# A change to a kernel

A Trainium2 kernel in raw Bass. Each change is traced through the code before it is run; then its result is given, and at the end why.

## The inputs

The reference program's inputs, by name, type and shape:

~~~text
x: float32 [4, 1024, 256]
ctx_1024: float32 [4, 77, 256]
L0_attn_in_proj_w: float32 [768, 256]
L0_attn_in_proj_b: float32 [768]
L0_attn_out_proj_w: float32 [256, 256]
L0_attn_out_proj_b: float32 [256]
L0_xattn_ln_gamma: float32 [256]
L0_xattn_ln_beta: float32 [256]
L0_xattn_w_q: float32 [256, 1024]
L0_xattn_w_kv: float32 [256, 2048]
L0_xattn_w_out: float32 [1024, 256]
L0_xattn_b_out: float32 [256]
L0_xattn_gate: float32 [1]
L0_ffn_w_gate: float32 [768, 256]
L0_ffn_w_up: float32 [768, 256]
L0_ffn_w_down: float32 [256, 768]
L1_attn_decay: float32 [16]
L1_attn_Wq: float32 [256, 256]
L1_attn_Wv: float32 [256, 256]
L1_attn_Wg: float32 [256, 256]
L1_attn_Wo: float32 [256, 256]
L1_attn_ln_gamma: float32 [256]
L1_attn_ln_beta: float32 [256]
L1_ffn_w_gate: float32 [704, 256]
L1_ffn_w_up: float32 [704, 256]
L1_ffn_w_down: float32 [256, 704]
~~~

## The kernel

This version passes the check below. Parts that the changes do not touch are left out, as marked.

~~~python
from contextlib import ExitStack, contextmanager
import concourse.bass as bass
from concourse import mybir
F32 = mybir.dt.float32
BF16 = mybir.dt.bfloat16
I32 = mybir.dt.int32
ALU = mybir.AluOpType
ACT = mybir.ActivationFunctionType
AX = mybir.AxisListType
RMAX = bass.bass_isa.ReduceOp.max
P = 128
B, S, D = 4, 1024, 256
CH = D // P
# ... lines 14 to 26 left out
KV = 77
# ... lines 28 to 32 left out
def semaphores(nc, prefix=""):
    held = []
    def sem(name):
        held.append(nc.alloc_semaphore(prefix + name))
        return held[-1]
    yield sem
    nc.clear_and_free_semaphores(held)
    nc.all_engine_barrier()
class Steps:
    def __init__(self, engine, sem, per=0, turn=0):
        self.engine, self.sem, self.per, self.base, self.k = engine, sem, per, turn * per, 0
    def then(self, ins):
        self.did(ins)
        self.after()
    def did(self, ins):
        self.k += 1
        ins.then_inc(self.sem, 1)
    def after(self):
        self.engine.wait_ge(self.sem, self.base + self.k)
    def end(self):
        assert self.k == self.per, (self.k, self.per)
# ... lines 54 to 59 left out
PIECES = ([(0, (0, 1, 2, 3), 0, 128, 128), (1, (0, 1), 0, 256, 256), (1, (2, 3), 0, 256, 256)]
# ... lines 61 to 101 left out
JOBS = FIRST_JOBS + [j for G in range(GROUPS) for j in [job_at(G, k) for k in range(NS)] if j] + LAST_JOBS
# ... lines 103 to 114 left out
        sem = ctx.enter_context(semaphores(nc))
        sb = lambda n, s, d=F32: ctx.enter_context(nc.sbuf_tensor(n, s, d))
        in_loaded, out_loaded, bias_loaded, made, turned, kept, ordered = (sem(n) for n in (
            "c_in_loaded", "c_out_loaded", "c_bias_loaded", "c_made", "c_turned", "c_kept", "c_ordered"))
        bias = sb("bias", [6, P])
# ... lines 120 to 124 left out
            def _(sp):
                sp.dma_start(w_in[:], A["L0_attn_in_proj_w"].rearrange("(m p) c -> p m c", p=P)).then_inc(in_loaded, 16)
                sp.dma_start(w_out[:], A["L0_attn_out_proj_w"].rearrange("(m p) c -> p m c", p=P)).then_inc(out_loaded, 16)
                sp.dma_start(env.X[:, 0:TB, :], A["x"][0].rearrange("(t p) c -> p t c", p=P)).then_inc(env.x_loaded[0], 16)
                sp.dma_start(env.b_out[:], A["L0_attn_out_proj_b"].partition_broadcast(P)).then_inc(env.b_out_loaded, 16)
                for b in range(1, B):
                    sp.dma_start(env.X[:, TB * b:TB * b + TB, :], A["x"][b].rearrange("(t p) c -> p t c", p=P)).then_inc(env.x_loaded[b], 16)
            @block.scalar
            def _(act):
                act.dma_start(bias[:], A["L0_attn_in_proj_b"].rearrange("(m p) -> m p", p=P)).then_inc(bias_loaded, 16)
# ... lines 135 to 185 left out
        sem = ctx.enter_context(semaphores(nc))
        sb = lambda n, s, d=F32: ctx.enter_context(nc.sbuf_tensor(n, s, d))
# ... lines 188 to 191 left out
        part = [sb(f"part{k}", [P, 2, S], BF16) for k in range(3)]
# ... lines 193 to 206 left out
        banks = env.banks
# ... lines 208 to 664 left out
def stage_cross_weights(nc, env, A):
    with ExitStack() as ctx:
        sem = ctx.enter_context(semaphores(nc))
        sb = lambda n, s, d=F32: ctx.enter_context(nc.sbuf_tensor(n, s, d))
        CK = B * KV
        room = env.XT[:].rearrange("p c n -> p (c n)")
# ... lines 671 to 677 left out
        cT = sb("cT", [P, CH, CK])
# ... lines 679 to 681 left out
        loaded, done, tanhed, bo_done, bo_out, vw_in = (sem(n) for n in (
            "w_loaded", "w_done", "w_tanhed", "w_bo_done", "w_bo_out", "w_vw_in"))
        vw_out = [sem(f"w_vw_out{k}") for k in range(4)]
        kept = [sem("w_kept_dve"), sem("w_kept_act")]
        ps = env.banks
        vw_d = nc.dram_tensor("vw_d", [B, HK + 1, D], F32, kind="Internal").ap()
        JOBS = ([("ctx", c) for c in range(CH)] + [("wq", m) for m in range(0, 8, 2)] + [("kv", m) for m in range(16)]
                + [("g", (h, c)) for h in range(HX) for c in range(CH)] + [("vw", (h, b)) for h in range(HX) for b in range(0, B, 2)])
        first = {kind: min(n for n, j in enumerate(JOBS) if j[0] == kind) for kind in ("kv", "g", "vw")}
# ... lines 691 to 743 left out
            def _(act):
                act.wait_ge(loaded, 128)
                act.activation(tanh_gate[:], gate[:], ACT.Tanh).then_inc(tanhed, 1)
                act.wait_ge(tanhed, 1)
                act.activation(bo[:], bo[:], ACT.Identity, scale=tanh_gate[0:1, :]).then_inc(bo_done, 1)
                keep(act, lambda o, i, s: act.activation(o, i, ACT.Identity, scale=s), 1)
            @block.vector
            def _(dve):
                keep(dve, lambda o, i, s: dve.tensor_scalar(o, i, s, None, ALU.mult), 0)
# ... lines 753 to 797 left out
def stage_cross_attention(nc, env, A):
    with ExitStack() as ctx:
        sem = ctx.enter_context(semaphores(nc))
        sb = lambda n, s, d=F32: ctx.enter_context(nc.sbuf_tensor(n, s, d))
# ... lines 802 to 817 left out
        ROUNDS = ((0, 4), (4, 8), (8, KC))
# ... lines 819 to 829 left out
        with nc.Block() as block:
            @block.sync
            def _(sp):
                env.f0_weights.load(sp, A)
# ... lines 834 to 932 left out
                def root(n, u, which, stat, out):
                    pool.wait_ge(stat, n + 1)
                    pool.tensor_tensor(var[:, u, which:which + 1], mv[:, u, which, 1:2], env.eps[:, 0:1], ALU.add).then_inc(vared[which], 1)
                    pool.wait_ge(vared[which], n + 1)
                    pool.tensor_tensor(rstd[:, u, which:which + 1], var[:, u, which:which + 1], env.mhalf[:, 0:1], ALU.pow).then_inc(out, 1)
# ... lines 938 to 941 left out
                def store(n, u):
                    pool.wait_ge(fin, n + 1)
                    pool.tensor_copy(env.X[:, tile(n), :], xo[:, u:u + 1, :]).then_inc(stored, 1)
# ... lines 945 to 955 left out
            def _(act):
                def exps(n, u):
                    for k, (h0, h1) in enumerate(BANK_HEADS):
# ... lines 959 to 964 left out
                        for h in range(h0, h1):
                            ins = act.activation(Pr[:, u, h * KV:(h + 1) * KV], psS[:, u, k, (h - h0) * KV:(h - h0 + 1) * KV], ACT.Exp,
                                                 bias=nmx[:, u, h:h + 1], accum_out=tot[:, u, h:h + 1])
                        ins.then_inc(exped, 1)
                def keep_inner(n, u):
# ... lines 970 to 972 left out
                    for c in range(CH):
                        ins = act.activation(xnT[:, u, c, :], psM[:, c * P:(c + 1) * P], ACT.Identity,
                                             scale=env.x_gb[:, 0, c:c + 1], bias=env.x_gb[:, 1, c:c + 1])
# ... lines 976 to 992 left out
            def _(pe):
# ... lines 994 to 1009 left out
                def turn(n, u, k):
# ... lines 1011 to 1020 left out
                    c0, c1 = ROUNDS[k]
# ... lines 1022 to 1064 left out
class Tail:
    def __init__(self, nc, ctx, sem, env, name, slots, psX, scale=None, turned=True, shifts=False, room=None):
        sb = lambda n, s, d=F32: ctx.enter_context(nc.sbuf_tensor(name + n, s, d))
        self.env, self.psX, self.scale, self.slots, self.is_turned = env, psX, scale, slots, turned
# ... lines 1069 to 1076 left out
        self.added, self.summed, self.stat, self.vared, self.rooted, self.fin, self.stored, self.xturned, self.xkept = (
            sem(f"t_{name}_{n}")
            for n in ("added", "summed", "stat", "vared", "rooted", "fin", "stored", "xturned", "xkept"))
    def add(self, dve, n, u, y, apart=False):
# ... lines 1081 to 1098 left out
    def root(self, pool, n, u):
        pool.wait_ge(self.stat, n + 1)
        pool.tensor_tensor(self.var[:, u:u + 1], self.mv[:, u, 1:2], self.env.eps[:, 0:1], ALU.add).then_inc(self.vared, 1)
        pool.wait_ge(self.vared, n + 1)
        pool.tensor_tensor(self.rstd[:, u:u + 1], self.var[:, u:u + 1], self.env.mhalf[:, 0:1], ALU.pow).then_inc(self.rooted, 1)
# ... lines 1104 to 1120 left out
        act.activation(x, r, ACT.Identity, scale=self.rstd[:, u:u + 1], bias=self.shift[:, u:u + 1]).then_inc(self.fin, 1)
    def store(self, pool, n, u):
        pool.wait_ge(self.fin, n + 1)
        pool.tensor_copy(self.env.X[:, bass.ds(n, 1), :], self.xo[:, u:u + 1, :]).then_inc(self.stored, 1)
# ... lines 1125 to 1138 left out
BLK = 512
NBLK = T // BLK
def stage_scale(nc, env, name, amax, unit, scale, factor):
    with ExitStack() as ctx:
        sem = ctx.enter_context(semaphores(nc, name))
        sb = lambda n, s, d=F32: ctx.enter_context(nc.sbuf_tensor(name + n, s, d))
        most, allmost, inv = sb("most", [P, 1]), sb("allmost", [P, 1]), sb("inv", [P, 1])
        row, wide = sb("row", [1, 1]), sb("wide", [1, P])
        reduced, turned, widened, spread, chain = sem("reduced"), sem("turned"), sem("widened"), sem("spread"), sem("chain")
# ... lines 1148 to 1168 left out
            def _(pe):
                pe.wait_ge(reduced, 1)
                pe.transpose(ROW, most[:], env.ident[:]).then_inc(turned, 1)
                pe.wait_ge(widened, 1)
                pe.transpose(BACK, wide[:], env.ident[0:1, 0:1]).then_inc(spread, 1)
class Ffn0Weights:
    def __init__(self, nc, ctx, env):
        self.W = env.room
        sem = ctx.enter_context(semaphores(nc, "f_"))
        self.nb = 6 * D // 32
        self.scale, self.inv = (ctx.enter_context(nc.sbuf_tensor("f_" + n, [P, 3 * self.nb], F32)) for n in ("scale", "inv"))
        self.loaded = [sem(f"loaded{k}") for k in range(3)]
        self.quantised = sem("quantised")
        self.steps = 0
    def load(self, sp, A):
        Wg, Wu = (self.W[:, k * 6 * D:(k + 1) * 6 * D].rearrange("p (m c) -> p m c", c=D) for k in range(2))
        Wd = self.W[:, 12 * D:18 * D].rearrange("p (m c) -> p m c", c=F0)
        sp.dma_start(Wg, A["L0_ffn_w_gate"].rearrange("(m p) c -> p m c", p=P)).then_inc(self.loaded[0], 16)
        sp.dma_start(Wu, A["L0_ffn_w_up"].rearrange("(m p) c -> p m c", p=P)).then_inc(self.loaded[1], 16)
        sp.dma_start(Wd, A["L0_ffn_w_down"].rearrange("(m p) c -> p m c", p=P)).then_inc(self.loaded[2], 16)
    def quantise(self, dve, n):
        if not 0 <= n < 24:
            return
        k, half, part = n // 8, n % 8 // 4, n % 4
# ... lines 1193 to 1219 left out
def stage_ffn0_weights(nc, env, unit_x, scale_x):
    with ExitStack() as ctx:
        sem = ctx.enter_context(semaphores(nc, "fw_"))
        sb = lambda n, s, d=F32: ctx.enter_context(nc.sbuf_tensor("fw_" + n, s, d))
        turned, kept, act_kept, free_again, reduced, spread, chain = (sem(n) for n in (
            "turned", "kept", "act_kept", "free_again", "reduced", "spread", "chain"))
        most, allmost = sb("most", [P, 1]), sb("allmost", [P, 1])
        W = env.room
        Wg, Wu = (W[:, k * 6 * D:(k + 1) * 6 * D].rearrange("p (m c) -> p m c", c=D) for k in range(2))
# ... lines 1229 to 1245 left out
            def _(pool):
                pool.wait_ge(reduced, 1)
                pool.partition_all_reduce(allmost[:], most[:], P, RMAX).then_inc(spread, 1)
            @block.scalar
            def _(act):
                for n in range(0, 9, 2):
                    act.wait_ge(turned, n + 1)
                    act.activation(copies[n], env.banks[:, n % 8, :], ACT.Copy).then_inc(free_again if n == 0 else act_kept, 1)
                act.wait_ge(act_kept, 4)
            @block.tensor
            def _(pe):
                for n, (src, m, c) in enumerate(turns):
                    if n == 32:
                        pe.wait_ge(free_again, 1)
                    mm = pe.transpose(env.banks[:, n // 4 % 8, (n % 4) * P:(n % 4 + 1) * P], src[:, m, c * P:(c + 1) * P], env.ident[:])
                    if n % 4 == 3:
                        mm.then_inc(turned, 1)
def stage_ffn0(nc, env, A):
    with ExitStack() as ctx:
        sem = ctx.enter_context(semaphores(nc, "f0_"))
        sb = lambda n, s, d=F32: ctx.enter_context(nc.sbuf_tensor(n, s, d))
        env.wguT, env.wdT = sb("wguT", [P, CH, 2, F0]), sb("wdT", [P, M0, D])
# ... lines 1268 to 1275 left out
        ps = env.banks
# ... lines 1277 to 1286 left out
        small = sb("f0_small", [P, 8])
# ... lines 1288 to 1295 left out
        with ExitStack() as inner, nc.Block() as block:
# ... lines 1297 to 1382 left out
            def _(pool):
                for j in range(UNITS):
                    pool.wait_ge(sig_int, j + 1)
                    pool.tensor_tensor(unit_of(j), unit_of(j), SG[:, j % 2, :, :], ALU.mult).then_inc(prod, 1)
            @block.scalar
            def _(act):
# ... lines 1389 to 1393 left out
                def scale(j):
# ... lines 1395 to 1422 left out
            def _(pe):
# ... lines 1424 to 1440 left out
                for b in range(NBLK):
                    for m in range(M0):
                        if b > 0:
                            pe.wait_ge(u_maxed, M0 * (b - 1) + m + 1)
                        else:
                            pe.wait_ge(g_kept, M0 * (NBLK - 1) + m + 1)
                        project(b, m, 1, u_done)
                for b in range(NBLK):
                    for m in range(M0):
                        if b > 0:
                            pe.wait_ge(v_int, M0 * (b - 1) + m + 1)
                        else:
                            pe.wait_ge(u_maxed, M0 * (NBLK - 1) + m + 1)
# ... lines 1454 to 1457 left out
        stage_scale(nc, env, "f0o_", most_h[:, :, 0:M0 // 2].rearrange("p b m -> p b m"), unit_o, s_o, f_o)
        o_step, o_int, y_done = sem("o_step"), sem("o_int"), sem("y_done")
        with ExitStack() as inner:
# ... lines 1461 to 1466 stand in the diff
                        dve.wait_ge(o_step, n + 1)
                        dve.tensor_scalar(OQ[:, u, :, :], OQ[:, u, :, :], MAGIC, None, ALU.subtract).then_inc(o_int, 1)
                    to_int(0, 0)
                    def step(n, u):
                        if before_end(n, 1):
                            to_int(n + 1, 1 - u)
                        if after_start(n, 1):
                            tail.finish(dve, n - 1, 1 - u, after_start(n, 3))
                        dve.wait_ge(y_done, n + 1)
                        tail.add(dve, n, u, ps[:, u, 0:D])
                    tiles(dve, step)
                    tail.finish(dve, NT - 1, 1)
                @block.gpsimd
                def _(pool):
                    def step(n, u):
                        tail.root(pool, n, u)
                        tail.store(pool, n, u)
                    tiles(pool, step)
                    pool.wait_ge(tail.stored, NT)
                @block.scalar
                def _(act):
                    def scale(n, u):
# ... lines 1489 to 1513 left out
def stage_product(nc, env, name, out, a, b, factor):
    with semaphores(nc, name) as sem, nc.Block() as block:
        multiplied = sem("multiplied")
        @block.vector
        def _(dve):
            if b is None:
                dve.tensor_scalar(out, a, factor, None, ALU.mult).then_inc(multiplied, 1)
            else:
                dve.tensor_tensor(out, a, b, ALU.mult).then_inc(multiplied, 1)
            dve.wait_ge(multiplied, 1)
CHUNKS = 19
W5 = -(-S // CHUNKS)
SLOTS = KV + CHUNKS
assert SLOTS % 2 == 0
GROUP = 32
LANES = B * GROUP
F1 = 704
M1 = -(-F1 // P)
LASTF = F1 - (M1 - 1) * P
HALF = F1 // 2
QB = 16
EXPONENT = 0x7F800000
# ... lines 1536 to 1550 stand in the diff
        z = sb("z", [P, 4, D])
        zg = sb("zg", [P, CH, BLK])
        st, mv = sb("st", [P, 4, 6]), sb("mv", [P, 4, 2])
# ... lines 1554 to 1560 stand in the diff
            sem(n) for n in names)
# ... lines 1562 to 1580 stand in the diff
                            mm = pe.transpose(ps[:, k, (CH * c + m) * P:(CH * c + m + 1) * P], W[:, m, k, c * P:(c + 1) * P], env.ident[:])
                    mm.then_inc(turned, 1)
            @block.vector
            def _(dve):
                for k in range(4):
                    dve.wait_ge(turned, k + 1)
                    dve.tensor_copy(WT[:, :, k, :], ps[:, k, :].rearrange("p (c n) -> p c n", c=CH)).then_inc(kept, 1)
                dve.wait_ge(kept, 4)
# ... lines 1589 to 1591 left out
        with nc.Block() as block:
            @block.sync
            def _(sp):
                sp.wait_ge(env.costs_set, 1)
# ... lines 1596 to 1601 stand in the diff
                    for m in range(CH):
                        dve.wait_ge(projected, 6 * n + m + 1)
# ... lines 1604 to 1606 left out
                        initial = state[:, m, BLK - 1:BLK] if half else 0.0
                        dve.tensor_tensor_scan(state[:, m, :], lam[:, m:m + 1].broadcast_to((P, BLK)), ps[:, m, :], initial,
                                               ALU.mult, ALU.add).then_inc(scanned, 1)
                    for m in range(CH):
                        dve.wait_ge(scanned, CH * n + m + 1)
                        dve.wait_ge(projected, 6 * n + 2 + m + 1)
                        dve.tensor_tensor(y[:, m, :], ps[:, 2 + m, :], state[:, m, :], ALU.mult).then_inc(y_done, 1)
                def inner(n):
# ... lines 1615 to 1624 left out
                    dve.wait_ge(rooted, n + 1)
                    for t in range(4):
                        dve.tensor_scalar(z[:, t, :], ps[:, 6 + t // 2, (t % 2) * D:(t % 2) * D + D], mv[:, t, 0:1], rstd[:, t:t + 1],
                                          ALU.subtract, ALU.mult).then_inc(z_done, 1)
                def gate(n):
# ... lines 1630 to 1641 stand in the diff
                            dve.wait_ge(o_done, 4 * n + t + 1)
                            tail.add(dve, 4 * n + t, t, ps[:, 6 + t // 2, (t % 2) * D:(t % 2) * D + D], apart=True)
                        if 0 <= t - 1 < 4:
                            tail.stats(dve, 4 * n + t - 1, t - 1)
                        if 0 <= t - 2 < 4:
                            tail.aggregate(dve, 4 * n + t - 2, t - 2)
                    dve.wait_ge(tail.xturned, 4 * n)
                    dve.wait_ge(tail.stored, 4 * n)
# ... lines 1650 to 1656 stand in the diff
                    pool.wait_ge(stats, 4 * n + 4)
                    pool.tensor_tensor(var[:], mv[:, :, 1], env.eps[:, 0:4], ALU.add).then_inc(vared, 1)
                    pool.wait_ge(vared, n + 1)
                    pool.tensor_tensor(rstd[:], var[:], env.mhalf[:, 0:4], ALU.pow).then_inc(rooted, 1)
                    for t in range(4):
                        tail.root(pool, 4 * n + t, t)
                    for t in range(4):
# ... lines 1664 to 1669 stand in the diff
            def _(act):
                def silus(n):
                    for m in range(CH):
# ... lines 1673 to 1692 stand in the diff
                    for k in which:
# ... lines 1694 to 1703 stand in the diff
                    for t in range(4):
                        if t == 0:
                            pe.wait_ge(tail.added, 4 * n)
                            pe.wait_ge(tail.xkept, 4 * n)
                        for c in range(CH):
                            mm = pe.transpose(ps[:, 6 + t // 2, (t % 2) * D + c * P:(t % 2) * D + (c + 1) * P], y[:, c, t * P:(t + 1) * P], env.ident[:])
# ... lines 1710 to 1713 left out
                    pe.wait_ge(z_done, 4 * n + 4)
                    for c in range(CH):
# ... lines 1716 to 1721 stand in the diff
                            mm = pe.matmul(ps[:, 6 + t // 2, (t % 2) * D:(t % 2) * D + D], zg[:, c, t * P:(t + 1) * P], WT[:, c, 3, :],
                                           start=c == 0, stop=c == CH - 1)
# ... lines 1724 to 1727 left out
                    pe.wait_ge(tail.added, 4 * n + 4)
                    for t in range(4):
                        pe.wait_ge(tail.fin, 4 * n + t + 1)
                        for c in range(CH):
# ... lines 1732 to 1841 stand in the diff
    return engine.tensor_scalar(magic, magic, 1.0, 1.5 * 2.0 ** 22, ALU.max, ALU.mult)
class Ffn1Weights:
    def __init__(self, nc, ctx, sem, env):
        sb = lambda n, s, d=F32: ctx.enter_context(nc.sbuf_tensor("g_" + n, s, d))
        self.env = env
        self.loaded, self.zeroed, self.quantised, self.turned, self.kept = (
            sem("w_" + n) for n in ("loaded", "zeroed", "quantised", "turned", "kept"))
        self.NB = (2 * M1 * D + 2 * F1) // QB
        self.W = sb("W", [P, self.NB * QB])
        self.magic = sb("magic", [P, self.NB * QB // 2])
        self.scale, self.inv = sb("scale", [P, self.NB]), sb("inv", [P, self.NB])
        self.gate, self.up = (self.W[:, k * M1 * D:(k + 1) * M1 * D].rearrange("p (m c) -> p m c", c=D) for k in range(2))
        self.down = self.W[:, 2 * M1 * D:self.NB * QB].rearrange("p (m c) -> p m c", c=F1)
        rows = lambda m: P if m < M1 - 1 else LASTF
        self.turns = [(w[0:rows(m), m, c * P:(c + 1) * P], rows(m), P, env.wguT[:, c, k, m * P:m * P + rows(m)])
# ... lines 1857 to 1859 left out
    def load(self, queue, A):
        full = (M1 - 1) * P
        for w, name in ((self.gate, "L1_ffn_w_gate"), (self.up, "L1_ffn_w_up")):
            queue.dma_start(w[:, 0:M1 - 1, :], A[name][0:full].rearrange("(m p) c -> p m c", p=P)).then_inc(self.loaded, 16)
            queue.dma_start(w[0:LASTF, M1 - 1, :], A[name][full:F1]).then_inc(self.loaded, 16)
        queue.dma_start(self.down, A["L1_ffn_w_down"].rearrange("(m p) c -> p m c", p=P)).then_inc(self.loaded, 16)
# ... lines 1866 to 1869 left out
    def quantise(self, dve, k):
        part, at = k // 8, k % 8
        n = self.NB // 2
        W = self.W[:, part * n * QB:(part + 1) * n * QB]
        blocks = W.rearrange("p (n k) -> p n k", k=QB)
        scale, inv = self.scale[:, part * n:(part + 1) * n], self.inv[:, part * n:(part + 1) * n]
# ... lines 1876 to 1918 left out
def stage_warping(nc, env, A):
    with ExitStack() as ctx:
        sem = ctx.enter_context(semaphores(nc, "d_"))
        sb = lambda n, s, d=F32: ctx.enter_context(nc.sbuf_tensor("d_" + n, s, d))
# ... lines 1923 to 1929 left out
        L = Lf[:, 0:SLOTS * W1].rearrange("p (s w) -> p s w", w=W1)
        Ln = L[:, :, ::-1]
# ... lines 1932 to 1937 left out
        (bound, carried, scanned, kept, chosen, started, ready, marked, left, mark_kept, sent) = (sem(n) for n in (
            "bound", "carried", "scanned", "kept", "chosen", "started", "ready", "marked", "left", "mark_kept", "sent"))
# ... lines 1940 to 1945 left out
        with nc.Block() as block:
# ... lines 1947 to 1960 left out
            def _(act):
                act.wait_ge(bound, 1)
                for s in range(SLOTS):
                    u, v = s % 2, 1 - s % 2
                    act.wait_ge(scanned, s + 1)
                    act.activation(Df[:, bass.ds(s * W5, W5)], least[:, u, :], ACT.Copy).then_inc(kept, 1)
                    act.activation(R[:, bass.ds(s + 1, 1), :], row[:, u:u + 1, :], ACT.Copy).then_inc(kept, 1)
                weights.keep(act)
            @block.tensor
            def _(pe):
                weights.turn(pe)
            @block.vector
            def _(dve):
# ... lines 1974 to 1976 left out
                for s in range(SLOTS):
                    u, v = s % 2, 1 - s % 2
                    costs = Df[:, bass.ds(s * W5 + W5, W5)]
# ... lines 1980 to 2002 left out
        with nc.Block() as block:
# ... lines 2004 to 2023 left out
            def _(act):
                for n in range(SLOTS):
                    u, v = n % 2, 1 - n % 2
                    act.wait_ge(marked, n + 1)
                    act.activation(H[:, bass.ds((SLOTS - 1 - n) * W5, W5)], mark[:, u, 1:W1][:, ::-1], ACT.Copy).then_inc(mark_kept, 1)
            @block.sync
            def _(sp):
                marks = env.path_d.rearrange("b (g x) -> (b g) x", g=GROUP)
                def load_path(c0, c1, left):
                    for b in reversed(range(B)):
                        skewed = env.path_d[b:b + 1, 0:CHUNKS * (SLOTS + 1) * W5].rearrange("o (c s w) -> (o s) c w", s=SLOTS + 1, w=W5)[0:KV]
                        c2 = min(c1, CHUNKS - 1)
# ... lines 2036 to 2046 left out
def stage_ffn1(nc, env, A, out):
    with ExitStack() as ctx:
        sem = ctx.enter_context(semaphores(nc, "h_"))
        sb = lambda n, s, d=F32: ctx.enter_context(nc.sbuf_tensor("h_" + n, s, d))
        NX, NH = D // QB, F1 // QB
        most = sb("most", [P, NX + NH])
        scale = sb("scale", [P, 3, NX + NH])
        inv = sb("inv", [P, 2, NX + NH])
# ... lines 2055 to 2060 left out
        ps = env.banks
        E, TX, TH, Y = 4, 5, 6, 7
        first = Tail(nc, ctx, sem, env, "u", 2, None, shifts=True)
# ... lines 2064 to 2078 left out
        first.place = final.place = place
# ... lines 2080 to 2086 left out
        with nc.Block() as block:
# ... lines 2088 to 2208 left out
            def _(dve):
# ... lines 2210 to 2224 left out
                def scales(n):
                    has_x, has_h = exists(n + 2), exists(n)
                    part = slice(0 if has_x else NX, NX + NH if has_h else NX)
# ... lines 2228 to 2327 left out
            def _(sp):
                for n in range(NT):
                    u = n % 2
                    sp.wait_ge(final.fin, n + 1)
                    sp.dma_start(out_tiles[:, place(n):place(n) + 1, :], final.xo[:, u:u + 1, :]).then_inc(out_sent[u], 16)
                for u in range(2):
                    sp.wait_ge(out_sent[u], 16 * (NT // 2))
def decoder(nc, A, out):
    env = Env()
    with ExitStack() as ctx:
        sb = lambda n, s, d=F32: ctx.enter_context(nc.sbuf_tensor(n, s, d))
        env.banks = ctx.enter_context(nc.psum_tensor("banks", [P, 8, 512], F32))
        env.X = sb("X", [P, NT, D])
        env.ident = sb("ident", [P, P])
        env.identb = sb("identb", [P, P], BF16)
        env.mhalf, env.eps, env.zero = sb("mhalf", [P, 8]), sb("eps", [P, 8]), sb("zero", [P, 1])
        env.amax = sb("amax", [P, NT])
        with ExitStack() as c1:
            sb1 = lambda n, s, d=F32: c1.enter_context(nc.sbuf_tensor(n, s, d))
            env.parts_d = nc.dram_tensor("parts_d", [B, NG, 2, 3, HD0, GH, S], BF16, kind="Internal").ap()
            env.ps = env.banks[:, 0:4, :].rearrange("p a n -> p (a n)")
            sem1 = c1.enter_context(semaphores(nc, "in_"))
# ... lines 2350 to 2358 left out
        env.ctx3 = sb("ctx3", [KV, B, 3, D], BF16)
        env.D_d = nc.dram_tensor("D_d", [B, GROUP * (SLOTS + 1) * W5], F32, kind="Internal").ap()
        env.path_d = nc.dram_tensor("path_d", [B, GROUP * SLOTS * W5], BF16, kind="Internal").ap()
# ... lines 2362 to 2367 stand in the diff
            env.G = sb3("G", [P, B, CH, HK])
            env.VW = sb3("VW", [P, B, KC, D])
            stage_cross_weights(nc, env, A)
            stage_cross_attention(nc, env, A)
        stage_ffn0(nc, env, A)
        sem = ctx.enter_context(semaphores(nc, "w1_"))
        env.costs_set, env.costs_blank, env.costs_in, env.path_first, env.path_rest = (sem(n) for n in (
            "costs_set", "costs_blank", "costs_in", "path_first", "path_rest"))
        env.path = sb("path", [KV, B, S], BF16)
        env.wguT = sb("wguT1", [P, CH, 2, F1])
        env.wdT = sb("wdT1", [P, M1, D])
        with ExitStack() as c4:
# ... lines 2380 to 2386 stand in the diff
        "L0_xattn_ln_gamma", "L0_xattn_ln_beta", "L0_xattn_w_q", "L0_xattn_w_kv", "L0_xattn_w_out", "L0_xattn_b_out",
        "L0_xattn_gate", "L0_ffn_w_gate", "L0_ffn_w_up", "L0_ffn_w_down", "L1_attn_decay", "L1_attn_Wq", "L1_attn_Wv",
        "L1_attn_Wg", "L1_attn_Wo", "L1_attn_ln_gamma", "L1_attn_ln_beta", "L1_ffn_w_gate", "L1_ffn_w_up", "L1_ffn_w_down")
def kernel(**inputs):
# ... lines 2391 to 2395 left out
    arrays, A = {}, {}
    for name in _INS:
        a = _np.ascontiguousarray(inputs[name])
        arrays[f"in_{name}_dram"] = a
        A[name] = nc.dram_tensor(f"in_{name}_dram", a.shape, _mybir.dt.from_np(a.dtype), kind="ExternalInput").ap()
# ... lines 2401 to 2404 left out
~~~

## The check

Each version is built for the chip and then run in the instruction-level simulator with its race detector on. The run must end, and the outputs must be finite and agree with the reference within bounds. A version can fail by a data race, a semaphore race, a deadlock, NaN or inf, wrong values, a read of memory that it has not written, or a refusal by the build. The simulator fills memory that was never written with NaN and refuses most reads of bytes that still belong to an earlier tile.

## Change 1, to the kernel above

~~~diff
--- before.py
+++ after.py
@@ -1461,6 +1461,9 @@
             OQ = env.room[:, 0:2 * M0 * P].rearrange("p (u m q) -> p u m q", u=2, m=M0)
             tail = Tail(nc, inner, sem, env, "f0", 2, ps[:, 2, :], scale=s_o, room=env.room[:, 2 * M0 * P:2 * M0 * P + 4 * D])
             with nc.Block() as block:
+                @block.sync
+                def _(sp):
+                    env.retention_raw.load(nc, sp, A)
                 @block.vector
                 def _(dve):
                     def to_int(n, u):
@@ -1536,15 +1539,30 @@
 FP4_MAX = 6.0
 LESS = 1.0 + 2.0 ** -22
 MAGIC4 = 1.5 * 2.0 ** 22
+class RetentionRaw:
+    def __init__(self, nc, ctx, env):
+        self.W = env.room[:, 10 * D:18 * D].rearrange("p (m k c) -> p m k c", m=CH, k=4)
+        self.lam = ctx.enter_context(nc.sbuf_tensor("r_lam", [P, CH], F32))
+        self.gb = ctx.enter_context(nc.sbuf_tensor("r_gb", [P, 2, CH], F32))
+        self.loaded = ctx.enter_context(semaphores(nc, "r0_"))("loaded")
+    def load(self, nc, sp, A):
+        for k, name in enumerate(("Wv", "Wq", "Wg", "Wo")):
+            sp.dma_start(self.W[:, :, k, :], A["L1_attn_" + name].rearrange("(m p) c -> p m c", p=P)).then_inc(self.loaded, 16)
+        with nc.allow_non_contiguous_dma(reason="a column per partition"):
+            for k, name in enumerate(("L1_attn_ln_gamma", "L1_attn_ln_beta")):
+                sp.dma_start(self.gb[:, k, :], A[name].rearrange("(c p) -> p c", p=P)).then_inc(self.loaded, 16)
+            heads = A["L1_attn_decay"]
+            for h in range(16):
+                sp.dma_start(self.lam[16 * (h % 8):16 * (h % 8) + 16, h // 8:h // 8 + 1],
+                             heads[h:h + 1].partition_broadcast(16)).then_inc(self.loaded, 16)
 def stage_retention(nc, env, A):
     with ExitStack() as ctx:
         sem = ctx.enter_context(semaphores(nc, "r_"))
         sb = lambda n, s, d=F32: ctx.enter_context(nc.sbuf_tensor("r_" + n, s, d))
         weights = env.weights
-        W = env.room[:, 10 * D:18 * D].rearrange("p (m k c) -> p m k c", m=CH, k=4)
+        raw = env.retention_raw
+        W, lam, gb = raw.W, raw.lam, raw.gb
         WT = sb("WT", [P, CH, 4, D])
-        lam = sb("lam", [P, CH])
-        gb = sb("gb", [P, 2, CH])
         state = sb("state", [P, CH, BLK])
         y = sb("y", [P, CH, BLK])
         sg = sb("sg", [P, CH, BLK])
@@ -1554,7 +1572,21 @@
         var, rstd = sb("var", [P, 4]), sb("rstd", [P, 4])
         ps = env.banks
         tail = Tail(nc, ctx, sem, env, "r", 4, ps[:, 7, :])
-        loaded, turned, kept = sem("loaded"), sem("wturned"), sem("wkept")
+        turned, kept = sem("wturned"), sem("wkept")
+        context = env.room[0:KV, 0:4 * D].rearrange("p (b c) -> p b c", b=B)
+        sq = env.room[:, 4 * D:8 * D].rearrange("p (c n) -> p c n", c=CH)
+        small = env.room[0:KV, 8 * D:10 * D].rearrange("p (b c) -> p b c", b=2)
+        Dr = env.room[0:KV, 10 * D:18 * D].rearrange("p (u n) -> p u n", u=2)
+        cT = sb("cT", [P, CH, B * KV])
+        ones = sb("ones", [P, KV])
+        aa = sb("aa", [KV, B])
+        tiny = sb("tiny", [KV, 1])
+        D2 = sb("D2", [KV, 4, BLK])
+        inv = sb("inv", [KV, 2, BLK])
+        GROUPS_D = ((0, 1), (2, 3), (4, 5), (6,), (7,))
+        (ctx_in, set_, ctx_turned, ctx_kept, ctx_parts, squared, sq_done, d_done, clamped, logged, rough, refining, rooted, sent) = (
+            sem("e_" + n) for n in ("ctx_in", "set", "ctx_turned", "ctx_kept", "ctx_parts", "squared", "sq_done", "d_done", "clamped",
+                                    "logged", "rough", "refining", "rooted", "sent"))
         names = ("projected", "scanned", "y_done", "silu", "y_turned", "st_done", "stats", "vared_", "rooted_", "z_done", "z_turned",
                  "z_kept", "gated", "o_done")
         (projected, scanned, y_done, silu, y_turned, st_done, stats, vared, rooted, z_done, z_turned, z_kept, gated, o_done) = (
@@ -1562,19 +1594,11 @@
         with nc.Block() as block:
             @block.sync
             def _(sp):
-                for k, name in enumerate(("Wv", "Wq", "Wg", "Wo")):
-                    sp.dma_start(W[:, :, k, :], A["L1_attn_" + name].rearrange("(m p) c -> p m c", p=P)).then_inc(loaded, 16)
-                with nc.allow_non_contiguous_dma(reason="a column per partition"):
-                    for k, name in enumerate(("L1_attn_ln_gamma", "L1_attn_ln_beta")):
-                        sp.dma_start(gb[:, k, :], A[name].rearrange("(c p) -> p c", p=P)).then_inc(loaded, 16)
-                    heads = A["L1_attn_decay"]
-                    for h in range(16):
-                        sp.dma_start(lam[16 * (h % 8):16 * (h % 8) + 16, h // 8:h // 8 + 1],
-                                     heads[h:h + 1].partition_broadcast(16)).then_inc(loaded, 16)
+                sp.dma_start(context, A["ctx_1024"].rearrange("b k c -> k b c")).then_inc(ctx_in, 16)
                 weights.load(sp, A)
             @block.tensor
             def _(pe):
-                pe.wait_ge(loaded, 16 * 22)
+                pe.wait_ge(raw.loaded, 16 * 22)
                 for k in range(4):
                     for c in range(CH):
                         for m in range(CH):
@@ -1596,6 +1620,27 @@
                 for b in range(B):
                     sp.dma_start(env.D_d[b:b + 1, :].rearrange("o (c x) -> (o c) x", c=GROUP),
                                  env.costs[GROUP * b:GROUP * b + GROUP, :]).then_inc(env.costs_blank, 16)
+                def store(b, c0, c1):
+                    skewed = env.D_d[b:b + 1, 0:CHUNKS * (SLOTS + 2) * W5].rearrange("o (c s w) -> (o s) c w", s=SLOTS + 2, w=W5)[1:1 + KV]
+                    c2 = min(c1, CHUNKS - 1)
+                    sp.dma_start(skewed[:, c0:c2, :], Dr[:, b % 2, c0 * W5:c2 * W5].rearrange("k (c w) -> k c w", w=W5)).then_inc(sent, 16)
+                    if c1 > c2:
+                        sp.dma_start(skewed[:, c2:c1, 0:S - c2 * W5], Dr[:, b % 2:b % 2 + 1, c2 * W5:S]).then_inc(sent, 16)
+                def load(b):
+                    sp.dma_start(env.costs[GROUP * b:GROUP * b + GROUP, :],
+                                 env.D_d[b:b + 1, :].rearrange("o (c x) -> (o c) x", c=GROUP)).then_inc(env.costs_in, 16)
+                sp.wait_ge(env.costs_blank, 16 * B)
+                for b in range(B - 1):
+                    sp.wait_ge(rooted, b + 1)
+                    store(b, 0, CHUNKS)
+                    sp.wait_ge(sent, 32 * (b + 1))
+                    load(b)
+                sp.wait_ge(rooted, B)
+                store(B - 1, 0, BLK // W5)
+                sp.wait_ge(rooted, B + 1)
+                store(B - 1, BLK // W5, CHUNKS)
+                sp.wait_ge(sent, 32 * (B - 1) + 48)
+                load(B - 1)
             @block.vector
             def _(dve):
                 def scan(n, half):
@@ -1630,12 +1675,36 @@
                     for m in range(CH):
                         dve.wait_ge(z_kept, CH * n + m + 1)
                         dve.tensor_tensor(zg[:, m, :], zg[:, m, :], sg[:, m, :], ALU.mult).then_inc(gated, 1)
+                def refine(g):
+                    first, many = GROUPS_D[g][0], len(GROUPS_D[g])
+                    b, u = first // 2, first % 2
+                    squares = D2[:, first % 4:first % 4 + many, :]
+                    rough_inv = inv[:, u:u + many, :]
+                    roots = Dr[:, b % 2, u * BLK:(u + many) * BLK].rearrange("k (i n) -> k i n", i=many)
+                    dve.wait_ge(rough, g + 1)
+                    if 2 <= b and u == 0:
+                        dve.wait_ge(sent, 32 * (b - 1))
+                    step = Steps(dve, refining, 2, g)
+                    step.then(dve.tensor_tensor(roots, squares, rough_inv, ALU.mult))
+                    step.then(dve.scalar_tensor_tensor(out=rough_inv, in0=roots, scalar=-1.0, in1=rough_inv, op0=ALU.mult, op1=ALU.mult))
+                    dve.scalar_tensor_tensor(out=roots, in0=rough_inv, scalar=3.0, in1=roots, op0=ALU.add, op1=ALU.mult).then_inc(rooted, 1)
+                def split_context(half):
+                    step = Steps(dve, ctx_parts, 4, half)
+                    rows, parts = context[:, 2 * half:2 * half + 2, :], env.ctx3[:, 2 * half:2 * half + 2, :, :]
+                    if half == 0:
+                        dve.wait_ge(ctx_in, 16)
+                    step.then(dve.tensor_copy(parts[:, :, 0, :], rows))
+                    step.then(dve.tensor_tensor(small, rows, parts[:, :, 0, :], ALU.subtract))
+                    step.then(dve.tensor_copy(parts[:, :, 1, :], small))
+                    step.then(dve.tensor_tensor(parts[:, :, 2, :], small, parts[:, :, 1, :], ALU.subtract))
                 scan(0, 0)
                 def step(n, half, last):
                     inner(n)
                     if not last:
                         scan(n + 1, 1 - half)
                     gate(n)
+                    if n in (3, 5, 7):
+                        refine((n - 3) // 2)
                     weights.quantise(dve, 2 * n)
                     for t in range(6):
                         if t < 4:
@@ -1650,7 +1719,11 @@
                     for t in range(4):
                         tail.finish(dve, 4 * n + t, t, False)
                     weights.quantise(dve, 2 * n + 1)
+                    if n in (0, 1):
+                        split_context(n)
                 halves(dve, step)
+                refine(3)
+                refine(4)
             @block.gpsimd
             def _(pool):
                 def step(n, half, last):
@@ -1664,6 +1737,8 @@
                         tail.store(pool, 4 * n + t, t)
                 pool.memset(env.costs[:], BIG).then_inc(env.costs_set, 1)
                 pool.wait_ge(env.costs_set, 1)
+                pool.memset(ones[:], 1.0).then_inc(set_, 1)
+                pool.memset(tiny[:], 1e-30).then_inc(set_, 1)
                 weights.zero(pool)
                 halves(pool, step)
             @block.scalar
@@ -1673,20 +1748,56 @@
                         act.wait_ge(projected, 6 * n + 4 + m + 1)
                         act.wait_ge(gated, CH * n)
                         act.activation(sg[:, m, :], ps[:, 4 + m, :], ACT.Silu).then_inc(silu, 1)
+                def clamp(m):
+                    act.wait_ge(d_done, m + 1)
+                    if m >= 4:
+                        act.wait_ge(rooted, m // 2 - 1)
+                    act.activation(D2[:, m % 4, :], ps[0:KV, 0, :], ACT.Relu, bias=aa[:, m // 2:m // 2 + 1]).then_inc(clamped, 1)
+                def square(m):
+                    act.wait_ge(tail.xkept, 4 * m + 4)
+                    if m >= 1:
+                        act.wait_ge(d_done, m)
+                    act.activation(sq, env.XT[:, :, BLK * m:BLK * m + BLK], ACT.Square).then_inc(sq_done, 1)
+                def root(g):
+                    first, many = GROUPS_D[g][0], len(GROUPS_D[g])
+                    squares, rough_inv = D2[:, first % 4:first % 4 + many, :], inv[:, first % 2:first % 2 + many, :]
+                    act.wait_ge(clamped, first + many)
+                    if g >= 1:
+                        act.wait_ge(rooted, g if g < 4 else 3)
+                    act.activation(rough_inv, squares, ACT.Ln, bias=tiny[:]).then_inc(logged, 1)
+                    act.wait_ge(logged, g + 1)
+                    act.activation(rough_inv, rough_inv, ACT.Exp, scale=-0.5).then_inc(rough, 1)
                 silus(0)
+                act.wait_ge(ctx_in, 16)
+                act.wait_ge(set_, 2)
+                for b in range(B):
+                    act.activation(sq[0:KV, 0, 0:D], context[:, b, :], ACT.Square, accum_out=aa[:, b:b + 1]).then_inc(squared, 1)
+                    act.wait_ge(squared, b + 1)
                 def step(n, half, last):
                     for m in range(CH):
                         act.wait_ge(z_turned, CH * n + m + 1)
                         act.wait_ge(o_done, 4 * n)
                         act.wait_ge(silu, CH * n + CH)
                         act.activation(zg[:, m, :], ps[:, 6 + m, :], ACT.Identity, scale=gb[:, 0, m:m + 1], bias=gb[:, 1, m:m + 1]).then_inc(z_kept, 1)
+                    if n == 0:
+                        for c in range(CH):
+                            act.wait_ge(ctx_turned, c + 1)
+                            act.activation(cT[:, c, :], ps[:, c, 0:B * KV], ACT.Copy, scale=-2.0).then_inc(ctx_kept, 1)
+                    else:
+                        clamp(n - 1)
                     if not last:
                         silus(n + 1)
                     for pair in range(2):
                         act.wait_ge(tail.xturned, 4 * n + 2 * pair + 2)
                         act.activation(env.XT[:, :, bass.ds(4 * P * n + 2 * P * pair, 2 * P)].rearrange("p c (t q) -> p c t q", t=2),
                                        ps[:, 6 + pair, :].rearrange("p (t c q) -> p c t q", t=2, c=CH), ACT.Copy).then_inc(tail.xkept, 2)
+                    square(n)
+                    if n in (2, 4, 6):
+                        root(n // 2 - 1)
                 halves(act, step)
+                root(3)
+                clamp(NBLK - 1)
+                root(4)
             @block.tensor
             def _(pe):
                 def project(n, which):
@@ -1694,10 +1805,34 @@
                         for m in range(CH):
                             if m == 0 and after_start(n, 1):
                                 pe.wait_ge((scanned, y_done, silu)[k], CH * n)
+                            if k == 0 and n == 2:
+                                pe.wait_ge(ctx_kept, m + 1)
+                            if k == 0 and m == 0 and n >= 3:
+                                pe.wait_ge(clamped, n - 2)
                             for c in range(CH):
                                 mm = pe.matmul(ps[:, CH * k + m, :], WT[:, c, k, m * P:(m + 1) * P], env.XT[:, c, bass.ds(BLK * n, BLK)],
                                                start=c == 0, stop=c == CH - 1)
                             mm.then_inc(projected, 1)
+                def turn_context():
+                    pe.wait_ge(ctx_in, 16)
+                    for c in range(CH):
+                        pe.wait_ge(scanned, CH + c + 1)
+                        for b in range(B):
+                            mm = pe.transpose(ps[:, c, b * KV:(b + 1) * KV], context[:, b, c * P:(c + 1) * P], env.ident[0:KV, 0:KV])
+                        mm.then_inc(ctx_turned, 1)
+                def distances(m):
+                    b, o = m // 2, ps[0:KV, 0, :]
+                    pe.wait_ge(set_, 2)
+                    pe.wait_ge(ctx_kept, CH)
+                    pe.wait_ge(sq_done, m + 1)
+                    pe.wait_ge(scanned, min(CH * (m + 2) + 1, CH * NBLK))
+                    if m >= 1:
+                        pe.wait_ge(clamped, m)
+                    for c in range(CH):
+                        pe.matmul(o, cT[:, c, b * KV:(b + 1) * KV], env.XT[:, c, BLK * m:BLK * m + BLK], start=c == 0, stop=False)
+                    for c in range(CH):
+                        mm = pe.matmul(o, ones[:], sq[:, c, :], start=False, stop=c == CH - 1)
+                    mm.then_inc(d_done, 1)
                 project(0, (0, 1, 2))
                 def step(n, half, last):
                     pe.wait_ge(y_done, CH * n + CH)
@@ -1716,6 +1851,10 @@
                         for t in range(4):
                             mm = pe.transpose(ps[:, 6 + c, t * P:(t + 1) * P], z[:, t, c * P:(c + 1) * P], env.ident[:])
                         mm.then_inc(z_turned, 1)
+                    if n == 0:
+                        turn_context()
+                    else:
+                        distances(n - 1)
                     pe.wait_ge(gated, CH * n + CH)
                     for t in range(4):
                         for c in range(CH):
@@ -1732,110 +1871,7 @@
                             mm = pe.transpose(ps[:, 6 + t // 2, (t % 2) * D + c * P:(t % 2) * D + (c + 1) * P], tail.xo[:, t, c * P:(c + 1) * P], env.ident[:])
                         mm.then_inc(tail.xturned, 1)
                 halves(pe, step)
-def stage_distances(nc, env, A):
-    with ExitStack() as ctx:
-        sem = ctx.enter_context(semaphores(nc, "e_"))
-        sb = lambda n, s, d=F32: ctx.enter_context(nc.sbuf_tensor("e_" + n, s, d))
-        context = env.room[0:KV, 0:B * D].rearrange("p (b c) -> p b c", b=B)
-        cT = sb("cT", [P, CH, B * KV])
-        aa = sb("aa", [KV, B])
-        root = sb("root", [KV, 2, BLK])
-        inv = sb("inv", [KV, 2, BLK])
-        tiny = sb("tiny", [KV, 1])
-        junk = sb("junk", [KV, D])
-        ones = sb("ones", [P, KV])
-        sq = env.room[:, 4 * D:4 * D + 2 * CH * BLK].rearrange("p (u c n) -> p u c n", u=2, c=CH)
-        D2 = sb("D2", [KV, 2, BLK])
-        Dr = sb("Dr", [KV, B, S])
-        part = env.room[0:KV, 12 * D:16 * D].rearrange("p (b c) -> p b c", b=B)
-        (loaded, turned, kept, squared, set_, sq_done, d_done, clamped, rooted, sent, parts, rough, refining, logged) = (sem(n) for n in (
-            "loaded", "turned", "kept", "squared", "set", "sq_done", "d_done", "clamped", "rooted", "sent", "parts", "rough", "refining", "logged"))
-        ps = env.banks
-        with nc.Block() as block:
-            @block.sync
-            def _(sp):
-                sp.dma_start(context[:], A["ctx_1024"].rearrange("b k c -> k b c")).then_inc(loaded, 16)
-                sp.wait_ge(env.costs_blank, 16 * B)
-                full = (CHUNKS - 1) * W5
-                for b in range(B):
-                    sp.wait_ge(rooted, 2 * b + 2)
-                    skewed = env.D_d[b:b + 1, 0:CHUNKS * (SLOTS + 2) * W5].rearrange("o (c s w) -> (o s) c w", s=SLOTS + 2, w=W5)[1:1 + KV]
-                    sp.dma_start(skewed[:, 0:CHUNKS - 1, :], Dr[:, b, 0:full].rearrange("k (c w) -> k c w", w=W5)).then_inc(sent, 16)
-                    sp.dma_start(skewed[:, CHUNKS - 1:CHUNKS, 0:S - full], Dr[:, b:b + 1, full:S]).then_inc(sent, 16)
-                    sp.wait_ge(sent, 32 * (b + 1))
-                    sp.dma_start(env.costs[GROUP * b:GROUP * b + GROUP, :],
-                                 env.D_d[b:b + 1, :].rearrange("o (c x) -> (o c) x", c=GROUP)).then_inc(env.costs_in, 16)
-            @block.gpsimd
-            def _(pool):
-                for n in range(NBLK):
-                    if n >= 2:
-                        pool.wait_ge(d_done, n - 1)
-                    x = env.XT[:, :, n * BLK:(n + 1) * BLK]
-                    pool.tensor_tensor(sq[:, n % 2, :, :], x, x, ALU.mult).then_inc(sq_done, 1)
-            @block.vector
-            def _(dve):
-                dve.memset(ones[:], 1.0).then_inc(set_, 1)
-                dve.memset(tiny[:], 1e-30).then_inc(set_, 1)
-                for c in range(CH):
-                    dve.wait_ge(turned, c + 1)
-                    dve.tensor_scalar(cT[:, c, :], ps[:, c, 0:B * KV], -2.0, None, ALU.mult).then_inc(kept, 1)
-                step = Steps(dve, parts)
-                dve.wait_ge(loaded, 16)
-                step.then(dve.tensor_copy(env.ctx3[:, :, 0, :], context[:]))
-                step.then(dve.tensor_tensor(part[:], context[:], env.ctx3[:, :, 0, :], ALU.subtract))
-                step.then(dve.tensor_copy(env.ctx3[:, :, 1, :], part[:]))
-                step.then(dve.tensor_tensor(env.ctx3[:, :, 2, :], part[:], env.ctx3[:, :, 1, :], ALU.subtract))
-                dve.wait_ge(squared, B)
-                def refine(n):
-                    u = n % 2
-                    dve.wait_ge(rough, n + 1)
-                    step = Steps(dve, refining, 3, n)
-                    step.then(dve.tensor_tensor(root[:, u, :], D2[:, u, :], inv[:, u, :], ALU.mult))
-                    step.then(dve.tensor_tensor(inv[:, u, :], root[:, u, :], inv[:, u, :], ALU.mult))
-                    step.then(dve.tensor_scalar(inv[:, u, :], inv[:, u, :], -0.5, 1.5, ALU.mult, ALU.add))
-                    dve.tensor_tensor(Dr[:, n // 2, (n % 2) * BLK:(n % 2 + 1) * BLK], root[:, u, :], inv[:, u, :], ALU.mult).then_inc(rooted, 1)
-                for n in range(NBLK):
-                    dve.wait_ge(d_done, n + 1)
-                    if n >= 2:
-                        refine(n - 2)
-                    dve.tensor_scalar(D2[:, n % 2, :], ps[0:KV, 2 + n % 2, :], aa[:, n // 2:n // 2 + 1], 0.0, ALU.add, ALU.max).then_inc(clamped, 1)
-                refine(NBLK - 2)
-                refine(NBLK - 1)
-            @block.scalar
-            def _(act):
-                act.wait_ge(loaded, 16)
-                for b in range(B):
-                    if b:
-                        act.wait_ge(squared, b)
-                    act.activation(junk[:], context[:, b, :], ACT.Square, accum_out=aa[:, b:b + 1]).then_inc(squared, 1)
-                act.wait_ge(set_, 2)
-                for n in range(NBLK):
-                    act.wait_ge(clamped, n + 1)
-                    if n >= 2:
-                        act.wait_ge(rooted, n - 1)
-                    act.activation(inv[:, n % 2, :], D2[:, n % 2, :], ACT.Ln, bias=tiny[:]).then_inc(logged, 1)
-                    act.wait_ge(logged, n + 1)
-                    act.activation(inv[:, n % 2, :], inv[:, n % 2, :], ACT.Exp, scale=-0.5).then_inc(rough, 1)
-            @block.tensor
-            def _(pe):
-                pe.wait_ge(loaded, 16)
-                for c in range(CH):
-                    for b in range(B):
-                        mm = pe.transpose(ps[:, c, b * KV:(b + 1) * KV], context[:, b, c * P:(c + 1) * P], env.ident[0:KV, 0:KV])
-                    mm.then_inc(turned, 1)
-                pe.wait_ge(kept, CH)
-                pe.wait_ge(set_, 2)
-                for n in range(NBLK):
-                    b = n // 2
-                    if n >= 2:
-                        pe.wait_ge(clamped, n - 1)
-                    o = ps[0:KV, 2 + n % 2, :]
-                    for c in range(CH):
-                        pe.matmul(o, cT[:, c, b * KV:(b + 1) * KV], env.XT[:, c, n * BLK:(n + 1) * BLK], start=c == 0, stop=False)
-                    pe.wait_ge(sq_done, n + 1)
-                    for c in range(CH):
-                        mm = pe.matmul(o, ones[:], sq[:, n % 2, c, :], start=False, stop=c == CH - 1)
-                    mm.then_inc(d_done, 1)
+                distances(NBLK - 1)
 def fp4_exponent(dve, xn, magic):
     return dve.tensor_scalar(magic.bitcast(I32), xn.bitcast(I32), EXPONENT, None, ALU.bitwise_and)
 def fp4_magic(engine, magic):
@@ -2362,6 +2398,7 @@
         env.XT = sb("XT", [P, CH, T])
         env.room = sb("room", [P, 18 * D])
         env.f0_weights = Ffn0Weights(nc, ctx, env)
+        env.retention_raw = RetentionRaw(nc, ctx, env)
         with ExitStack() as c3:
             sb3 = lambda n, s, d=F32: c3.enter_context(nc.sbuf_tensor(n, s, d))
             env.x_gb = sb3("x_gb", [P, 2, CH])
@@ -2380,7 +2417,6 @@
             env.costs = c4.enter_context(nc.sbuf_tensor("costs", [LANES, (SLOTS + 1) * W5], F32))
             env.weights = Ffn1Weights(nc, c4, sem, env)
             stage_retention(nc, env, A)
-            stage_distances(nc, env, A)
             stage_warping(nc, env, A)
         stage_ffn1(nc, env, A, out)
 _INS = ("x", "ctx_1024", "L0_attn_in_proj_w", "L0_attn_in_proj_b", "L0_attn_out_proj_w", "L0_attn_out_proj_b",
~~~

### Trace

1. Hunks, in order.
- ffn0's last block: a sync program calls `env.retention_raw.load`.
- `RetentionRaw`: `W` in room[10D:18D], `r_lam`, `r_gb`, semaphore `r0_loaded`.
- stage_retention setup: `raw`; room views `context` (0:4D), `sq` (4D:8D), `small` (8D:10D), `Dr` (10D:18D); `cT`, `ones`, `aa`, `tiny`, `D2` (4 slots), `inv` (2 slots); fourteen `e_` semaphores.
- First block: the loads leave, the `context` load comes, and PE waits on `raw.loaded`.
- Sync: `store`/`load` of the distances.
- Vector: `refine`, `split_context`.
- Pool: two memsets on `set_`.
- Scalar: `clamp`, `square`, `root`, the norms `aa`, the copy to `cT`.
- PE: waits in `project`, `turn_context` (banks 0 and 1), `distances` (bank 0).
- `stage_distances` and its call go; `RetentionRaw` is built in `decoder`.

2. Does the early load hit live bytes? With F0 = 768 and M0 = 6, `OQ` takes 2·6·128 = 1536 floats = 6D, and the tail's room is 6D to 10D. `W` starts at 10D. The load makes 4 + 2 + 16 = 22 DMAs, and `pe.wait_ge(raw.loaded, 16 * 22)` precedes the transposes of `W`. `Dr` reuses those bytes only in the next block, after PE's reads. That closes.

3. Space, in bytes per partition.
- Base: X 32768, constants 964, ctx3 6144, XT 32768, room 18432, f0 scales 1152, lam and gb 24, path 8192, wguT1 11264, wdT1 6144, costs 97·54·4 = 20952. Sum 138804.
- Ffn1Weights: 17920 + 8960 + 2240, giving 167924.
- Retention: WT 8192, state/y/sg 12288, z/zg 8192, small ones 160, giving 196756.
- New: 2464 + 308 + 20 + 8192 + 4096 = 15080, giving 211836.
- The tail's `xo` with four slots adds 4096: 215932, and perhaps 4096 more.

The active size is 229376. The Trainium skill gives about 212992 once a 16 KiB descriptor scratch is reserved. The line that creates `nc`, which could size that scratch, is left out. No DMA on the Pool queue is printed. This remains a real risk of a refusal, not a settled one.

4. Bank 0. In step 0 PE's `turn_context` waits `scanned` >= 3 + c, which is scan(1)'s read of bank c. ACT copies the result to `cT`, and project(2) waits `ctx_kept` m+1. `distances(m)` waits `scanned` 2(m+2)+1: 5 for m=0, 11 for m=3, and min(19,16)=16 for m=7. project(3) waits `clamped` 1, project(7) waits 5. Reads and writes of bank 0 are ordered by these lines.

5. `sq`. `square(m)` waits `d_done` m before overwriting; `distances(m)` waits `sq_done` m+1, which follows `xkept` 4m+4. The norm pass writes `sq[0:KV, 0, 0:D]` with a wait on `squared` after each. Ordered.

6. `split_context`: `Steps(dve, ctx_parts, 4, half)` waits 1 to 4, then 5 to 8, and every producer is awaited. `ones` and `tiny` are set by two memsets, and both readers wait for `set_` 2. No gap there.

7. `refine` arithmetic. With y near 1/sqrt(d): roots = d·y, rough_inv = -d·y², roots = (3 - d·y²)·d·y, near 2·sqrt(d). The old result was sqrt(d). A uniform factor of two on path costs does not alter which path is least. Operands are SBUF, all starting at partition 0.

8. Which semaphore is `rooted`? The new tuple assigns `(... rough, refining, rooted, sent) = (sem("e_" + n) ...)`. Directly below, an unchanged statement assigns `(projected, scanned, y_done, silu, y_turned, st_done, stats, vared, rooted, z_done, ...)` from `names`, where that place is `"rooted_"`. The second assignment rebinds the Python name before any closure runs. Every `rooted` in the stage is therefore the layer norm's semaphore; `e_rooted` is allocated and never used.

9. Who increments it? Pool does: `pool.tensor_tensor(rstd[:], ...ALU.pow).then_inc(rooted, 1)`, once per block n. DVE also does, at the end of `refine`. By the end of block 0 its value is 1 from Pool alone, while refine(0) runs only in DVE's step 3.

10. Sync by hand. After `costs_blank` 64, the wait `sp.wait_ge(rooted, b + 1)` for b=0 asks for 1, and Pool's block 0 meets it. `store(0, 0, CHUNKS)` then reads `Dr[:, 0, ...]`, with no distances in it: those bytes still hold retention weights, finite and written. `sp.wait_ge(sent, 32)` follows, then a load. For b=1 the wait asks for 2, met by Pool's block 1; for b=2 it asks for 3. None implies that a `refine` has run.

11. Does anything else order that DMA against DVE? refine(0) writes `Dr[:, 0, 0:1024]` as `roots` in step 3. Its waits are `rough` 1 and, only under `if 2 <= b and u == 0`, `sent`. For b=0 no `sent` wait is made. Sync's wait implies Pool's block 0 only. So the DMA read of `Dr` slot 0 and the DVE write have no edge either way. The same holds for slot 1 in refine(1). This is a data race whatever the timing.

12. Further effects. After refine(0), `rooted` can reach 5 by DVE's own increment, so DVE's `dve.wait_ge(rooted, n + 1)` at n=4 passes without Pool's fifth increment, and `rstd` is read unordered with Pool's write. That is also a wait met by the wrong increment, but it comes after refine(0)'s first write of `Dr`. ACT's `clamp(4)` wait for 1 is likewise met by Pool too early. Left alone, the stored costs would be weights instead of distances, giving wrong paths.

13. Deadlock? Extra increments only let the waits pass sooner. `refine(2)` needs `sent` 32 and `refine(3)` 64, and both arrive. None found.

14. Ranking. The rebound `rooted` is certain from printed lines. Its earliest consequence is the distance store's DMA read of `Dr` unordered with refine(0)'s write; the semaphore confusion at n=4 follows it. A refusal for space would precede both but hangs on the unseen scratch size. The forecast is a data race.

Verdict before the run: it fails with a data race (chance of passing: 3 in 100).

### Result

The version was refused by the build.

~~~text
AssertionError: ran out of SBUF while allocating tensor r_D2 (dt.float32[77, 4, 512]); need 8192B, have 4764B (base=224580, top=229344)
  line 2438, in kernel: decoder(nc, A, out)
  line 2419, in decoder: stage_retention(nc, env, A)
  line 1584, in stage_retention: D2 = sb("D2", [KV, 4, BLK])
  line 1561, in <lambda>: sb = lambda n, s, d=F32: ctx.enter_context(nc.sbuf_tensor("r_" + n, s, d))
~~~

## Trying a fix

The allocator stops at `r_D2`: base 224580 plus 8192 exceeds top 229344, with only 4764 bytes left. `inv` comes next with 4096, so the stage is more than 7500 bytes over. Step 3 counted too low a base. The added line `D2 = sb("D2", [KV, 4, BLK])` tips it over. A repair must supply more than 7500 bytes. `env.wguT` is allocated and holds 2816 floats per partition. Its printed writers, `weights.turn` and `weights.keep`, run only in `stage_warping`; the left-out `zero` likely touches only raw weights. D2 needs 2048 floats and is finished before that stage, so it can live there. Behind this lies the fault of step 8: the `names` tuple rebinds `rooted`. Naming the layer norm's semaphore `z_rooted`, at its binding, increment and wait, leaves `rooted` to the distances.

~~~diff
--- before.py
+++ after.py
@@ -1582,5 +1582,5 @@
         aa = sb("aa", [KV, B])
         tiny = sb("tiny", [KV, 1])
-        D2 = sb("D2", [KV, 4, BLK])
+        D2 = env.wguT[:].rearrange("p c k n -> p (c k n)")[0:KV, 0:4 * BLK].rearrange("p (u n) -> p u n", u=4)
         inv = sb("inv", [KV, 2, BLK])
         GROUPS_D = ((0, 1), (2, 3), (4, 5), (6,), (7,))
@@ -1590,5 +1590,5 @@
         names = ("projected", "scanned", "y_done", "silu", "y_turned", "st_done", "stats", "vared_", "rooted_", "z_done", "z_turned",
                  "z_kept", "gated", "o_done")
-        (projected, scanned, y_done, silu, y_turned, st_done, stats, vared, rooted, z_done, z_turned, z_kept, gated, o_done) = (
+        (projected, scanned, y_done, silu, y_turned, st_done, stats, vared, z_rooted, z_done, z_turned, z_kept, gated, o_done) = (
             sem(n) for n in names)
         with nc.Block() as block:
@@ -1668,5 +1668,5 @@
                             dve.nop(nofuse=True)
                         dve.bn_aggr(mv[:, t, :], st[:, t, :]).then_inc(stats, 1)
-                    dve.wait_ge(rooted, n + 1)
+                    dve.wait_ge(z_rooted, n + 1)
                     for t in range(4):
                         dve.tensor_scalar(z[:, t, :], ps[:, 6 + t // 2, (t % 2) * D:(t % 2) * D + D], mv[:, t, 0:1], rstd[:, t:t + 1],
@@ -1731,5 +1731,5 @@
                     pool.tensor_tensor(var[:], mv[:, :, 1], env.eps[:, 0:4], ALU.add).then_inc(vared, 1)
                     pool.wait_ge(vared, n + 1)
-                    pool.tensor_tensor(rstd[:], var[:], env.mhalf[:, 0:4], ALU.pow).then_inc(rooted, 1)
+                    pool.tensor_tensor(rstd[:], var[:], env.mhalf[:, 0:4], ALU.pow).then_inc(z_rooted, 1)
                     for t in range(4):
                         tail.root(pool, 4 * n + t, t)
~~~

With D2 inside `env.wguT`, `inv` ends at about 228,700, which leaves about 640 bytes. `rooted` now counts only the five `refine` calls: the stores wait for 1 to 5, `clamp` for at most 2 and `root` for at most 3, and each count arrives before it can block. The next stage overwrites `env.wguT` only after the barrier. The risks are a left-out writer of `env.wguT`, a left-out use of the old names, and an unprinted hazard; a pass is likelier. Chance of passing: 80 in 100.

The patched version failed with a data race.

~~~text
RaceCondition: Serialization hazard (Pool instruction with Q7 core 4 writing SBUF partitions 64-79 then Pool instruction with Q7 core 0 writing SBUF partitions 64-79): the earlier instruction is Pool instruction #508 and engine Pool is only synchronized with Pool instructions through #506 when the current instruction issues; two Q7 cores both reading, or both writing, the same 16 SBUF partitions at the same time can corrupt data and hang the Pool engine (seen on trn2 hardware). Make the Pool engine wait for the earlier instruction's completion before it issues the current one.
Earlier instruction:
I-18005 :  PL Memset out=[dt.float32@r_tiny_set:[[1, 77], [1, 1]]] mode=Const constant=228737632  update:S[r_e_set]++1
Current instruction:
I-18006 :  PL Memset out=[dt.float32@g_W_set+288000:[[4480, 64], [1, 256]]] mode=Const constant=0  update:S[w1_w_zeroed]++1
~~~

### A second try, on top of the first

The first fault is gone: the build now allocates everything, and a second fault that the refusal hid shows. Memset `r_tiny` (#508) starts at partition 0 and covers 77 partitions, so core 4 writes 64-76. The next memset, from `weights.zero(pool)`, writes `g_W` at offset 288000 = 64 * 4480 + 1280, so it starts at partition 64, where core 0 writes 64-79. Pool is synchronized only through #506, the `env.costs` memset awaited by `costs_set`; #507 is `ones`, #508 `tiny`. The change put both memsets after that wait and added none of its own. Pool must see both complete before `zero`. `pool.wait_ge(set_, 2)` after the `tiny` memset supplies this, and covers `ones`, whose core 4 also writes 64-79.

~~~diff
--- before.py
+++ after.py
@@ -1740,4 +1740,5 @@
                 pool.memset(ones[:], 1.0).then_inc(set_, 1)
                 pool.memset(tiny[:], 1e-30).then_inc(set_, 1)
+                pool.wait_ge(set_, 2)
                 weights.zero(pool)
                 halves(pool, step)
~~~

The wait closes the hazard: `set_` reaches 2 only when both memsets have finished, and neither waits on anything, so no deadlock comes of it. The Pool instructions from `weights.zero` onward keep the order of the passing kernel, and no space is added. The message also shows `zero` writing `g_W`, not `env.wguT`. What remains is a later unseen fault in the interleaved distances, whose printed waits on bank 0, `D2`, `inv`, `sq` and `Dr` all close when counted. Chance of passing: 85 in 100.

The patched version passed the check.

The run confirms that the stage fits and that the Pool wait closes the reported hazard; the patched version was not run on a chip. It cures the faults, for the check, and gives up only the freedom to start `zero` or fill `env.wguT` earlier. The rename was not tested alone. The first try calls `weights.turn` a writer of `env.wguT`, but the tensor engine has no SBUF write port; `keep` is likely the writer. That placement rested on left-out lines, `zero` and `keep` among them.

## Why change 1 failed

The refusal came from live allocations together: before the change `stage_distances` allocated after retention's buffers were freed, while the change holds both sets at once. The printed buffers before `D2` sum to 199548 B without the tail. The remaining 25032 B of the base is likely a 16384 B reserve plus 8648 B of tail, padding and whatever else is not printed; the Trainium skill's SBUF page states such a reserve.

Two more faults lay behind it. The Trainium skill's GPSIMD page says that consecutive Pool instructions are not a barrier between the Q7 cores, and in a compute instruction the cores are counted from the operand's start partition. Two memsets with different starts can therefore put two cores on the same partitions, and where they do, they need a completion wait or an explicit drain between them. Before the change `zero` followed an awaited memset, and the vector engine set `ones` and `tiny`.

The other is the rebound `rooted`, which step 8 found. Each stage formerly had its own scope, so the names could not meet. No run showed this fault alone.

On a chip. The build refuses this version, so no program exists and nothing reaches a chip.

The trace in hindsight. Step 3 went wrong, and step 14 built on it. The trace reached "215932, and perhaps 4096 more" and quoted a limit of 212992, so its own figures were already 2940 B over. It then wrote "a real risk of a refusal, not a settled one", because the line creating `nc` is left out and no Pool DMA is printed. That the reserve might be absent had no support.

The printed code sufficed with the roughly 208 KiB of step 3: 199548 + 8192 + 4096 = 211836 B with no tail at all, leaving about 1,000 B. The indexing `tail.xo[:, t, c * P:(c + 1) * P]` over four slots, D wide, needs 4096 B.

Step 6 said "No gap there" after checking only the readers of `ones` and `tiny`. The next call is `weights.zero(pool)`, and its operand had to be asked about as well. Its body is left out, but `LASTF` = 704 - 640 = 64 hints at a start on partition 64.

Steps 8 to 11 hold by the code, but that race needs a built program, so the refusal comes first.

To carry over. When a change merges a stage into another that keeps its own buffers, add up every live allocation per partition against the roughly 208 KiB that are usable, counting a 77-row tensor at its full bytes. If that sum exceeds the limit, rank the refusal ahead of any race. Then check merged names for rebinding, and each Pool instruction added before another whose operand may start on a different partition.
